# A change to a kernel

A Trainium2 kernel in raw Bass. Each change is traced through the code before it is run; then its result is given, and at the end why.

## The inputs

The reference program's inputs, by name, type and shape:

~~~text
x: float32 [32, 64, 256]
ctx_2048: float32 [32, 64, 256]
mask_BxS2_bf1: bool [32, 64]
L0_attn_wq: float32 [256, 256]
L0_attn_bq: float32 [256]
L0_attn_wk: float32 [256, 256]
L0_attn_bk: float32 [256]
L0_attn_wv: float32 [256, 256]
L0_attn_bv: float32 [256]
L0_attn_wo: float32 [256, 256]
L0_attn_bo: float32 [256]
L0_xattn_Wq: float32 [256, 256]
L0_xattn_Wk: float32 [256, 64]
L0_xattn_Wv: float32 [256, 64]
L0_xattn_Wo: float32 [256, 256]
L0_ffn_gate_w: float32 [8, 256]
L0_ffn_w_gate: float32 [8, 256, 176]
L0_ffn_w_up: float32 [8, 256, 176]
L0_ffn_w_down: float32 [8, 176, 256]
L0_ffn_shgate_w: float32 [256]
L0_ffn_shw_gate: float32 [256, 352]
L0_ffn_shw_up: float32 [256, 352]
L0_ffn_shw_down: float32 [352, 256]
~~~

## The kernel

This version passes the check below. Parts that the changes do not touch are left out, as marked.

~~~python
from contextlib import ExitStack
import numpy as np
import concourse.bass as bass
from concourse import mybir
F32 = mybir.dt.float32
U32 = mybir.dt.uint32
I32 = mybir.dt.int32
U8 = mybir.dt.uint8
BF16 = mybir.dt.bfloat16
F32R = mybir.dt.float32r
ALU = mybir.AluOpType
ACT = mybir.ActivationFunctionType
AX = mybir.AxisListType
P = 128
B, S, D = 32, 64, 256
TILES = B * S // P
KC = D // P
HEADS, DH = 16, 16
GROUPS = 4
SEQS = P // S
HALF = HEADS // 2
NE, H = 8, 176
HC = H // 2
HS = 352
HS_LAST = HS - 2 * P
ROUTE = NE + 1
SLOT_TILES = 2 * TILES + NE - 1
SPARE = SLOT_TILES * P + 2
# ... lines 29 to 44 stand in the diff
W_SHGATE = W_DOWN + NE * 2 * D
W_SHUP = W_SHGATE + KC * HS
W_SHDOWN = W_SHUP + KC * HS
W_END = W_SHDOWN + 3 * D
FIRST_SPLIT = 1
W_PARTS = 14
# ... lines 51 to 57 stand in the diff
def wait(eng, sem, count):
    if isinstance(count, int) and count <= 0:
        return
    eng.wait_ge(sem, count)
def has(t, ahead):
# ... lines 63 to 68 stand in the diff
            before[t]()
        body(t, t % 2)
    with eng.Fori(0, len(STEADY) // 2) as pair:
# ... lines 72 to 80 left out
def build(nc, a, out):
    with ExitStack() as ctx:
        def sb(name, shape, dt=F32):
            return ctx.enter_context(nc.sbuf_tensor(name, shape, dt))
# ... lines 85 to 92 left out
        consts = sb("consts", [P, sum(CONST_PARTS.values())])
        def part(packed, parts, name):
            at = 0
            for other, width in parts.items():
                if other == name:
                    return packed[:, at:at + width]
                at += width
        out_rows = part(consts, CONST_PARTS, "out_rows")
        spare_rows = part(consts, CONST_PARTS, "spare_rows")
        rev8 = part(consts, CONST_PARTS, "rev8")
        not_first = [part(consts, CONST_PARTS, f"not_first{b}").rearrange("p (e t) -> p e t", e=NE) for b in range(len(BATCHES))]
        iota_slot = part(consts, CONST_PARTS, "iota_slot")
# ... lines 105 to 111 stand in the diff
        zeros = sb("zeros", [P, ROW])
        w_hi = sb("w_hi", [P, W_ALL], F32R)
# ... lines 114 to 118 left out
        ve3 = sb("ve3", [P, 1])
        rs3 = sb("rs3", [P, TILES])
# ... lines 121 to 134 stand in the diff
        posf = sb("posf", [P, 2, TILES])
        pos = sb("pos", [P, TILES, 2], U32)
# ... lines 137 to 230 left out
        e_h = sb("e_h", [P, 2, H])
# ... lines 232 to 244 stand in the diff
            v_ready q1_ready qe_ready qf_ready kvs_mm kvs_ready numden_mm den_ready rden_ready o_ready oT_mm oT_ready
# ... lines 246 to 259 left out
        sm = {n: sem(n) for n in names.split()}
# ... lines 261 to 270 left out
        def _(sp):
# ... lines 272 to 287 left out
            next_ctx(1, 1)
# ... lines 289 to 294 stand in the diff
                sp.dma_start(w_stage[:, half, :], a["w_ffn"][:, bass.ds(c * W_PART, W_PART)]).then_inc(sm[f"w_part{half}"], 16)
# ... lines 296 to 307 left out
            def clear_end(e):
                end = sp.value_load(zend_i[0:1, e:e + 1], min_val=0, max_val=ZERO_ROW - P)
                sp.dma_start(xs_d[bass.ds(end, P), :], zeros[:, :]).then_inc(sm["ended"], 16)
# ... lines 311 to 315 left out
            sp.wait_ge(sm["starts_ready"], 1)
# ... lines 317 to 325 stand in the diff
            sp.wait_ge(sm["sent1"], 2 * 16 * BATCHES[1][1])
# ... lines 327 to 332 left out
            def store_out(t, n):
                sp.wait_ge(sm["comb_ready"], t // 2 + 1)
                sp.wait_ge(sm["x3_ready"], t + n)
# ... lines 336 to 345 left out
            sp.wait_ge(sm["stored"], 16 * (PAIRS + 1))
        @block.gpsimd
        def _(pool):
            nc.gpsimd.memset(neg_half[:, :], -0.5).then_inc(sm["consts_p"], 1)
            nc.gpsimd.memset(eps[:, :], LN_EPS).then_inc(sm["consts_p"], 1)
            pool.wait_ge(sm["consts_p"], 2)
            def rstd(mv, ve, rs, mv_sem, ve_sem, rs_sem, n):
                pool.wait_ge(mv_sem, n)
                nc.gpsimd.tensor_tensor(ve, mv, eps[:, :], ALU.add).then_inc(ve_sem, 1)
# ... lines 355 to 362 left out
            def rstd3(t):
# ... lines 364 to 367 left out
                nc.gpsimd.tensor_tensor(nb3[:, bass.ds(t, 1)], neg_mean3[:, :], rs3[:, bass.ds(t, 1)], ALU.mult).then_inc(sm["ln3_nb"], 1)
            def add_bo(t):
                pool.wait_ge(sm["ln1_done"], t + 1)
                xt = x_all[:, bass.ds(t, 1), :].rearrange("p t d -> p (t d)")
                nc.gpsimd.tensor_tensor(xt, xt, bo[:, :], ALU.add).then_inc(sm["xbo_ready"], 1)
            def score_bias(t):
                wait(pool, sm["sc_ready"], t)
                ko = spread(key_off[:, bass.ds(t, 1), :], 1, HEADS)
                nc.gpsimd.tensor_tensor(bias_t[:, :].rearrange("p (h k) -> p h k", h=HEADS),
                                        alibi[:, :].rearrange("p (h k) -> p h k", h=HEADS), ko,
                                        ALU.add).then_inc(sm["bias_ready"], 1)
# ... lines 379 to 383 left out
            def split_low(c, half):
                pool.wait_ge(sm["w_hi_ready"], c + 1)
                cols = bass.ds(c * W_PART, W_PART)
# ... lines 387 to 394 stand in the diff
                pool.wait_ge(sm["pos_ready"], b + 1)
                pool.wait_ge(sm["fields_ready"], b + 1)
                pool.wait_ge(sm["ids_ready"], 2)
                pool.wait_ge(sm["row_ready"], t + 1)
                for r in range(2):
                    nc.gpsimd.indirect_dma_start(
                        out=xs_d[:, :], out_offset=bass.IndirectOffsetOnAxis(ap=pos[:, t, r:r + 1], axis=0),
                        in_=x_send[:, t, :], in_offset=None).then_inc(sm[f"sent{b}"], 16)
            def body(t, q):
# ... lines 404 to 414 left out
                    rstd2(t)
# ... lines 416 to 421 stand in the diff
                pool.wait_ge(sm["w_out"], 16 * W_OUT)
# ... lines 423 to 425 left out
            attention_iterations(pool, body, TILES, {0: before_0, 1: before_1, 4: row_ids})
# ... lines 427 to 442 stand in the diff
                alone(pool, sm["pool_passed"])
# ... lines 444 to 448 left out
            def sum_y(k):
                pool.wait_ge(sm[f"y_in{k}"], 16)
                nc.gpsimd.tensor_tensor(yg[:, k, :, 0, :], yg[:, k, :, 0, :], yg[:, k, :, 1, :], ALU.add).then_inc(sm["ysum_ready"], 1)
# ... lines 452 to 454 left out
        def _(pe):
# ... lines 456 to 491 left out
            def query_kv(t):
                pe.wait_ge(sm["kvs_ready"], t + 1)
# ... lines 494 to 498 left out
                mm.then_inc(sm["numden_mm"], 1)
# ... lines 500 to 551 left out
            def transpose_probs(t):
                pe.wait_ge(sm["exp_ready"], t + 1)
                for b in range(8):
                    mm = T.transpose(ps[:, B0 + b // 4, (b % 4) * P:(b % 4 + 1) * P], sc[:, b * P:(b + 1) * P],
                                     ident[:, :])
                mm.then_inc(sm["prT_mm"], 1)
# ... lines 558 to 580 left out
            def transpose_x3(t):
                pe.wait_ge(sm["ln3_done"], t + 1)
                pe.wait_ge(sm["sc_ready"], min(t + 3, TILES) if isinstance(t, int) else t + 3)
                for k in range(KC):
                    mm = T.transpose(ps[:, B3, k * P:(k + 1) * P], xn3[:, k * P:(k + 1) * P], ident[:, :])
                mm.then_inc(sm["xT_mm"], 1)
            def router(t):
                pe.wait_ge(sm["xn3T_ready"], t + 1)
                if isinstance(t, int):
                    wait(pe, sm["logits_ready"], t)
                pe.wait_ge(sm["vbd_ready"], min(t + 4, TILES) if isinstance(t, int) else t + 4)
                for k in range(KC):
                    mm = T.matmul(ps[:, B2, 0:ROUTE], xn3T[:, k, :], w_route[:, k, :], start=(k == 0), stop=(k == KC - 1))
# ... lines 594 to 607 stand in the diff
                    T.matmul(ps[:, bank, 0:D], zeros[:, 0:P], zeros[:, 0:D], start=True, stop=True)
            def fill_warm(t, n):
                if isinstance(t, int) and t < 2:
                    keep_warm(A3, n)
            def body(t, q):
# ... lines 613 to 616 left out
                if has(t, 1):
# ... lines 618 to 623 stand in the diff
                    project_kv(t + 1)
# ... lines 625 to 665 left out
                return mm
# ... lines 667 to 673 stand in the diff
            def shared_half(bank, base, p, done):
                for k in range(KC):
                    mm = product(ps[:, bank, 0:HS], s_xh[:, p, k, :], s_xl[:, p, k, :], slice(0, P),
                                 slice(base + k * HS, base + (k + 1) * HS), k == 0, k == KC - 1)
                mm.then_inc(done, 1)
# ... lines 679 to 692 stand in the diff
                wait(pe, sm["s_hl_ready"], t)
                T.transpose(ps[:, bank, 0:P], s_h[:, p, 0:P], ident[:, :])
                T.transpose(ps[:, bank, P:2 * P], s_h[:, p, P:2 * P], ident[:, :])
                T.transpose(ps[0:HS_LAST, bank, 2 * P:3 * P], s_h[:, p, 2 * P:HS], ident[:, :]).then_inc(sm["hT_mm"], 1)
            def shared_down(t, p, bank=DN):
                pe.wait_ge(sm["s_hl_ready"], t + 1)
                wait(pe, sm["x3_ready"], t)
                for c in range(3):
                    rows = slice(0, P if c < 2 else HS_LAST)
                    mm = product(ps[:, bank, 0:D], s_hh[rows, p, c, :], s_hl[rows, p, c, :], rows,
                                 slice(W_SHDOWN + c * D, W_SHDOWN + (c + 1) * D), c == 0, c == 2)
                mm.then_inc(sm["s_down_mm"], 1)
# ... lines 705 to 707 left out
            transpose_x3(12)
            project_ctx(15, 1)
            project_q2(15)
# ... lines 711 to 749 stand in the diff
                shared_gate_up(t, t % 2)
                if t == DRAIN_SHARED + 1:
# ... lines 752 to 759 stand in the diff
                    shared_down(t - 2, t % 2)
# ... lines 761 to 793 left out
            pe.wait_ge(sm["s_h_ready"], EARLY_SHARED - 1)
# ... lines 795 to 798 left out
            for i in range(SLOT_TILES + 2):
                p = i % 2
                late = EARLY_SHARED + i - SLOT_TILES
# ... lines 802 to 812 left out
                if i == 2:
                    pe.wait_ge(sm["x3_ready"], EARLY_SHARED)
                    pe.wait_ge(sm["pos_ready"], 2)
# ... lines 816 to 836 left out
        def _(act):
# ... lines 838 to 852 left out
            def copy_xn2T(t):
                act.wait_ge(sm["xn2T_mm"], t + 1)
                wait(act, sm["q2_mm"], t)
                A.activation(xn2T[:, :, :].rearrange("p c t -> p (c t)"), ps[:, A0, 0:D], ACT.Copy).then_inc(sm["xn2T_ready"], 1)
# ... lines 857 to 867 left out
            def copy_oT(t):
                act.wait_ge(sm["oT_mm"], t + 1)
                wait(act, sm["attn_mm"], t)
                A.activation(oT[:, :, :].rearrange("p c t -> p (c t)"), ps[:, A1, 0:D], ACT.Copy).then_inc(sm["oT_ready"], 1)
            def copy_o2T(t):
                act.wait_ge(sm["o2T_mm"], t + 1)
                wait(act, sm["xo_mm"], t)
                A.activation(o2T[:, :, :].rearrange("p c t -> p (c t)"), ps[:, A3, 0:D], ACT.Copy).then_inc(sm["o2T_ready"], 1)
            def copy_xn1T(t):
                act.wait_ge(sm["xn1T_mm"], t + 1)
                wait(act, sm["q_mm"], t)
                A.activation(xn1T[:, :, :].rearrange("p c t -> p (c t)"), ps[:, A0, 0:D], ACT.Copy).then_inc(sm["xn1T_ready"], 1)
# ... lines 880 to 892 left out
            def ln3_norm(t):
                act.wait_ge(sm["ln3_nb"], t + 1)
                wait(act, sm["xT_mm"], t)
                normalise3(t, xn3[:, :]).then_inc(sm["ln3_done"], 1)
                normalise3(t, x_send[:, bass.ds(t, 1), 0:D].rearrange("p t d -> p (t d)")).then_inc(sm["row_ready"], 1)
            def route_exp(b):
                t0, n = BATCHES[b]
                act.wait_ge(sm["lgs_ready"], b + 1)
                A.activation(pe8[:, t0:t0 + n, :], lgs[:, t0:t0 + n, :], ACT.Exp).then_inc(sm["pe8_ready"], 1)
            def shared_gates(b):
                t0, n = BATCHES[b]
# ... lines 904 to 907 left out
                A.activation(sg4[:, T], sgt[:, T], ACT.Identity, bias=quarter[:, :], scale=0.25).then_inc(sm["sg4_ready"], 1)
# ... lines 909 to 921 left out
            def body(t, q):
# ... lines 923 to 933 left out
                if has(t, 0):
# ... lines 935 to 941 stand in the diff
                if has(t, 1):
# ... lines 943 to 960 left out
            def shared_x_high(t, p):
                act.wait_ge(sm["s_xT_mm"], t + 1)
                wait(act, sm["s_up_mm"], t - 1)
                A.activation(s_xh[:, p, :, :].rearrange("p c t -> p (c t)"), ps[:, TX, 0:D], ACT.Copy).then_inc(sm["s_xh_ready"], 1)
            def shared_tanh(t, bank):
                act.wait_ge(sm["s_gate_mm"], t + 1)
                wait(act, sm["s_gg_ready"], t)
                A.activation(s_th[:, :], ps[:, bank, 0:HS], ACT.Tanh, scale=0.5).then_inc(sm["s_th_ready"], 1)
            def sh_high(t, p, bank=HT):
                act.wait_ge(sm["hT_mm"], t + 1)
                wait(act, sm["s_down_mm"], t - 1)
                A.activation(s_hh[:, p, 0:2, :].rearrange("p c t -> p (c t)"), ps[:, bank, 0:2 * P], ACT.Copy)
# ... lines 973 to 979 stand in the diff
                    sh_high(t - 1, (t - 1) % 2)
            act.wait_ge(sm["kvs_mm"], TILES)
            act.wait_ge(sm["qf_ready"], TILES)
            act.wait_ge(sm["kvs_ready"], TILES)
# ... lines 984 to 987 left out
            v_block(15, 1)
            score_exp(14)
# ... lines 990 to 1016 stand in the diff
                act.wait_ge(sm["e_xT_mm"], i + 1)
# ... lines 1018 to 1045 left out
            for i in range(SLOT_TILES - 3, SLOT_TILES + 2):
                late = EARLY_SHARED + i - SLOT_TILES
                if i > SLOT_TILES:
                    copy_y(i - 2, (i - 2) % 4)
# ... lines 1050 to 1056 stand in the diff
                    slots_high(i + 2, i % 2)
                if i >= SLOT_TILES - 1:
                    shared_x_high(late + 1, (late + 1) % 2)
# ... lines 1060 to 1066 left out
        def _(v):
# ... lines 1068 to 1082 left out
            def ln1_norm(t):
                v.wait_ge(sm["ln1_rs"], t + 1)
                wait(v, sm["xn1T_mm"], t)
                V.tensor_scalar(xn1[:, :], xt(t), mv1[:, 0:1], rs1[:, :], ALU.subtract, ALU.mult).then_inc(sm["ln1_done"], 1)
            def k_v_bias(t):
                v.wait_ge(sm["kv_mm"], t + 1)
                wait(v, sm["kf_ready"], t)
                V.tensor_tensor(k1[:, :], ps[:, A2, 0:D], bkv[:, 0:D], ALU.add).then_inc(sm["k1_ready"], 1)
                wait(v, sm["kvs_mm"], t)
                V.tensor_tensor(vo[:, :, 0:32], ps[:, A2, D:2 * D].rearrange("p (g e) -> p g e", e=32),
                                bkv[:, D:2 * D].rearrange("p (g e) -> p g e", e=32), ALU.add).then_inc(sm["v_ready"], 1)
# ... lines 1094 to 1097 left out
            def q_feature(t):
                v.wait_ge(sm["qe_ready"], t + 1)
                wait(v, sm["numden_mm"], t)
# ... lines 1101 to 1104 left out
            def block_diagonal(t):
                v.wait_ge(sm["kvs_mm"], t + 1)
                wait(v, sm["numden_mm"], t)
# ... lines 1108 to 1115 left out
                last.then_inc(sm["kvs_ready"], 1)
            def divide(t):
                nd = ps[:, A1, 0:2 * (P + HALF)].rearrange("p (c n) -> p c n", c=2)
                v.wait_ge(sm["numden_mm"], t + 1)
                V.tensor_scalar(den[:, :, :], nd[:, :, P:P + HALF], DEN_EPS, None, ALU.add).then_inc(sm["den_ready"], 1)
# ... lines 1121 to 1124 left out
                V.tensor_tensor(o[:, :].rearrange("p (c h e) -> p c h e", c=2, e=DH),
                                nd[:, :, 0:P].rearrange("p c (h e) -> p c h e", e=DH),
                                spread(rden[:, :, :].rearrange("p c (h o) -> p c h o", o=1), 3, DH),
                                ALU.mult).then_inc(sm["o_ready"], 1)
            def residual1(t):
                v.wait_ge(sm["attn_mm"], t + 1)
                v.wait_ge(sm["xbo_ready"], t + 1)
                V.tensor_tensor(xt(t), ps[:, A1, 0:D], xt(t), ALU.add).then_inc(sm["x1_ready"], 1)
# ... lines 1133 to 1156 left out
            def scale_values(t):
# ... lines 1158 to 1162 left out
                V.tensor_tensor(o2[:, :].rearrange("p (h e) -> p h e", e=DH), nd[:, :, 0:DH],
                                spread(rsum[:, :].rearrange("p (h o) -> p h o", o=1), 2, DH), ALU.mult).then_inc(sm["o2_ready"], 1)
            def residual2(t):
                v.wait_ge(sm["xo_mm"], t + 1)
                V.tensor_tensor(xt(t), ps[:, A3, 0:D], xt(t), ALU.add).then_inc(sm["x2_ready"], 1)
# ... lines 1168 to 1176 left out
            def negate_mean3(t):
                v.wait_ge(sm["ln3_mv"], t + 1)
                wait(v, sm["ln3_nb"], t)
                V.tensor_scalar(neg_mean3[:, :], mv3[:, 0:1], -1.0, None, ALU.mult).then_inc(sm["neg_mean_ready"], 1)
            def keep_logits(t):
                v.wait_ge(sm["route_mm"], t + 1)
                V.tensor_copy(lg[:, bass.ds(t, 1), :].rearrange("p t e -> p (t e)"), ps[:, B2, 0:ROUTE]
                              ).then_inc(sm["logits_ready"], 1)
            step = [0]
            def chained(ins):
                step[0] += 1
                ins.then_inc(sm["routing"], 1)
                v.wait_ge(sm["routing"], step[0])
# ... lines 1190 to 1193 left out
            def tiles_of(b):
                t0, n = BATCHES[b]
                return slice(t0, t0 + n), n
            def choice(b, name):
                n, at = BATCHES[b][1], 0
# ... lines 1199 to 1204 left out
            def route_scores(b):
                T, n = tiles_of(b)
                v.wait_ge(sm["logits_ready"], T.stop)
                chained(V.tensor_reduce(choice(b, "nmx"), lg[:, T, 0:NE], AX.X, ALU.max))
                V.tensor_tensor(lgs[:, T, :], lg[:, T, 0:NE], by_expert(choice(b, "nmx")), ALU.subtract).then_inc(sm["lgs_ready"], 1)
            def route_softmax(b):
                T, n = tiles_of(b)
                v.wait_ge(sm["pe8_ready"], b + 1)
                chained(V.tensor_reduce(psum8[:, T], pe8[:, T, :], AX.X, ALU.add))
                chained(V.reciprocal(choice(b, "prec"), psum8[:, T]))
                chained(V.tensor_tensor(choices(b, "prob"), pe8[:, T, :], by_expert(choice(b, "prec")), ALU.mult))
            def route_top(b, r):
                T, n = tiles_of(b)
                prob, is_top, top = choices(b, "prob"), choices(b, "is_top"), tops[:, r, T]
                chained(V.tensor_reduce(top, prob, AX.X, ALU.max))
                chained(V.tensor_tensor(is_top, prob, by_expert(top), ALU.is_equal))
                chained(V.tensor_tensor(is_top, is_top, by_tile(rev8[:, :], n), ALU.mult))
            def route_expert(b, r):
                T, n = tiles_of(b)
                prob, is_top, top_e = choices(b, "prob"), choices(b, "is_top"), choice(b, "top_e")
# ... lines 1225 to 1229 left out
            def route_hot(b):
                t0, n = BATCHES[b]
                T, n = tiles_of(b)
                V.tensor_copy(hot_b[:, :, t0 * NE:(t0 + n) * NE], hot[:, :, T, :].rearrange("p r t e -> p r (t e)")
                              ).then_inc(sm["hotb_ready"], 1)
            def route_weights(b):
# ... lines 1236 to 1240 left out
                w_first = x_send[:, T, D + 1:D + 2].rearrange("p t o -> p (t o)")
                chained(V.tensor_tensor(w_first, total, tops[:, 0, T], ALU.mult))
# ... lines 1243 to 1264 stand in the diff
                V.tensor_copy(pos[:, T, :], posf[:, :, T].rearrange("p r t -> p t r")).then_inc(sm["pos_ready"], 1)
            def clear_rows():
                ends = upto[1][:, :, BATCHES[1][1]:].rearrange("p e o -> p (e o)")
                V.tensor_copy(zend_i[:, :], ends[0:1, :]).then_inc(sm["ends_ready"], 1)
            def slot_counts(b):
# ... lines 1270 to 1282 left out
            def full_taken():
                chained(V.memset(capped[:, 0:1], 0.0))
                chained(V.tensor_scalar(capped[:, 1:NE + 1], cum[:, :], float(FULL_SLOTS), None, ALU.min))
                chained(V.memset(taken[:, NE:NE + 1], 0.0))
                chained(V.tensor_tensor(taken[:, 0:NE], capped[:, 1:NE + 1], capped[:, 0:NE], ALU.subtract))
                chained(V.tensor_tensor(taken_step[:, :], taken[:, 1:NE + 1], taken[:, 0:NE], ALU.subtract))
            def slot_table(b):
# ... lines 1290 to 1304 left out
            def cross_constants():
# ... lines 1306 to 1310 left out
                V.tensor_scalar(key_off[:, :, :], mask_u8[:, :, :], -1.0, BIG, ALU.add, ALU.mult).then_inc(sm["consts_v"], 1)
                V.memset(ones_b[:, :], 1.0).then_inc(sm["consts_v"], 1)
# ... lines 1313 to 1315 left out
            def body(t, q):
# ... lines 1317 to 1322 stand in the diff
                    cross_constants()
# ... lines 1324 to 1329 left out
                if first:
# ... lines 1331 to 1336 stand in the diff
                if has(t, 2):
# ... lines 1338 to 1347 stand in the diff
                    scale_values(t - 2)
                if has(t, 0):
                    ln2_norm(t)
                if has(t, -1):
                    score_add(t - 1)
# ... lines 1353 to 1360 stand in the diff
            V.tensor_scalar(bkv[:, 0:D], bkv[:, 0:D], 1.0, None, ALU.add).then_inc(sm["consts_v"], 1)
            v.wait_ge(sm["heads_in"], 16)
            V.tensor_scalar(bq1[:, :], bq1[:, :], 1.0, None, ALU.add).then_inc(sm["consts_v"], 1)
            v.wait_ge(sm["consts_v"], HEAD_CONSTS)
            attention_iterations(v, body, TILES, {})
            def shared_x_low(t, p):
                v.wait_ge(sm["s_xh_ready"], t + 1)
                V.tensor_tensor(s_xl[:, p, :, :].rearrange("p c t -> p (c t)"), ps[:, TX, 0:D],
                                s_xh[:, p, :, :].rearrange("p c t -> p (c t)").bitcast(F32), ALU.subtract).then_inc(sm["s_xl_ready"], 1)
            def shared_h(t, p, gate, up):
                v.wait_ge(sm["s_th_ready"], t + 1)
                V.scalar_tensor_tensor(out=s_gg[:, :], in0=s_th[:, :], scalar=1.0, in1=ps[:, gate, 0:HS],
                                       op0=ALU.add, op1=ALU.mult).then_inc(sm["s_gg_ready"], 1)
                v.wait_ge(sm["s_gg_ready"], t + 1)
                v.wait_ge(sm["s_up_mm"], t + 1)
                wait(v, sm["hT_mm"], t - 1)
                V.scalar_tensor_tensor(out=s_h[:, p, :], in0=s_gg[:, :], scalar=sg4[:, bass.ds(t, 1)], in1=ps[:, up, 0:HS],
                                       op0=ALU.mult, op1=ALU.mult).then_inc(sm["s_h_ready"], 1)
            def sh_low(t, p, bank=HT):
                v.wait_ge(sm["s_hh_ready"], t + 1)
                V.tensor_tensor(s_hl[:, p, 0:2, :].rearrange("p c t -> p (c t)"), ps[:, bank, 0:2 * P],
                                s_hh[:, p, 0:2, :].rearrange("p c t -> p (c t)").bitcast(F32), ALU.subtract)
                V.tensor_tensor(s_hl[0:HS_LAST, p, 2, :], ps[0:HS_LAST, bank, 2 * P:3 * P],
                                s_hh[0:HS_LAST, p, 2, :].bitcast(F32), ALU.subtract).then_inc(sm["s_hl_ready"], 1)
            def residual3(t, bank=DN):
                v.wait_ge(sm["s_down_mm"], t + 1)
# ... lines 1387 to 1393 stand in the diff
                    sh_low(t - 1, (t - 1) % 2)
# ... lines 1395 to 1456 stand in the diff
                V.tensor_tensor(xl[:, p, :, :].rearrange("p c t -> p (c t)"), ps[:, EX + p, 0:D],
                                xh[:, p, :, :].rearrange("p c t -> p (c t)").bitcast(F32), ALU.subtract).then_inc(sm["e_xl_ready"], 1)
            def gate_half(i, p):
                v.wait_ge(sm["e_th_ready"], i + 1)
                V.scalar_tensor_tensor(out=e_gg[:, p, :], in0=e_th[:, p, :], scalar=1.0, in1=ps[:, EG + p, 0:H],
                                       op0=ALU.add, op1=ALU.mult).then_inc(sm["e_gg_ready"], 1)
            def up_half(i, p):
                v.wait_ge(sm["e_gg_ready"], i + 1)
                wait(v, sm["e_hT_mm"], i - 1)
                V.scalar_tensor_tensor(out=e_h[:, p, :], in0=e_gg[:, p, :], scalar=0.5, in1=ps[:, EG + p, H:2 * H],
                                       op0=ALU.mult, op1=ALU.mult).then_inc(sm["e_h_ready"], 1)
# ... lines 1468 to 1476 left out
            def id_and_weight(i):
                q = i % 4
                v.wait_ge(sm["second_ready"], i + 1)
                V.scalar_tensor_tensor(out=id_w[:, i, :], in0=xs[:, q, D + 2:D + 4], scalar=second[:, i:i + 1], in1=xs[:, q, D:D + 2],
                                       op0=ALU.mult, op1=ALU.add).then_inc(sm["id_w_ready"], 1)
# ... lines 1482 to 1517 left out
            def combine(k):
                v.wait_ge(sm["ysum_ready"], k + 1)
                v.wait_ge(sm["x3_ready"], 2 * k + 2)
# ... lines 1521 to 1535 left out
def kernel(**inputs):
# ... lines 1537 to 1544 left out
    pos = np.arange(P)
# ... lines 1546 to 1566 left out
    consts = {
        "out_rows": SPARE + np.arange(TILES)[None, :] // 2 * 4 * P + 4 * pos[:, None] + np.arange(TILES)[None, :] % 2 * 2,
        "spare_rows": 2 + np.arange(SLOT_TILES)[None, :] * P + pos[:, None],
        "rev8": np.tile(NE - np.arange(NE), (P, 1)),
        **{f"not_first{b}": np.tile(np.arange(NE * (n + 1)) % (n + 1) > 0, (P, 1)) for b, (_, n) in enumerate(BATCHES)},
        "base": np.tile(np.arange(NE) * REGION, (P, 1)),
# ... lines 1573 to 1579 stand in the diff
        assert out.shape == (P, sum(widths.values()))
        return np.ascontiguousarray(out)
    arrays = {
        "x": i["x"], "ctxT": np.ascontiguousarray(i["ctx_2048"].reshape(TILES, P, KC, P).transpose(3, 0, 2, 1)),
        "mask": np.ascontiguousarray(np.repeat(i["mask_BxS2_bf1"].view(np.uint8).reshape(TILES, SEQS, S).transpose(1, 0, 2), S, axis=0)),
        "ident": np.eye(P, dtype=np.float32),
# ... lines 1586 to 1591 stand in the diff
        "xw": chunks(np.concatenate([i["L0_xattn_Wk"]] * 2 + [i["L0_xattn_Wv"], i["L0_xattn_Wq"][:, q_cols]], 1)),
        "xw_last": chunks(np.concatenate([i["L0_xattn_Wo"][o_rows], i["L0_ffn_gate_w"].T, i["L0_ffn_shgate_w"][:, None]], 1)),
# ... lines 1594 to 1604 left out
~~~

## The check

Each version is built for the chip and then run in the instruction-level simulator with its race detector on. The run must end, and the outputs must be finite and agree with the reference within bounds. A version can fail by a data race, a semaphore race, a deadlock, NaN or inf, wrong values, a read of memory that it has not written, or a refusal by the build. The simulator fills memory that was never written with NaN and refuses most reads of bytes that still belong to an earlier tile.

## Change 1, to the kernel above

~~~diff
--- before.py
+++ after.py
@@ -29,16 +29,16 @@
 REGION = B * S + P
 ZERO_ROW = NE * REGION
 ROW = D + 5
-BATCHES = ((0, 12), (12, 4))
+BATCHES = ((0, 8), (8, 8))
 DRAIN_SHARED = 3
 EARLY_SHARED = 8
 FULL_SLOTS = (2 * BATCHES[0][1] * P - NE * (P - 1) + P - 1) // P
 PAIRS = TILES // 2
-CHOICE_PARTS = {"nmx": 1, "prec": 1, "prob": NE, "is_top": NE, "top_e": 1, "gap": 11, "sum": 1, "w_second": 1}
+CHOICE_PARTS = {"nmx": 1, "prec": 1, "prob": NE, "is_top": NE, "top_e": 1, "sum": 1, "w_second": 1}
 CHOICE_COLS = sum(CHOICE_PARTS.values())
 HEAD_PARTS = {"bq": KC, "own_head": HALF, "block_mask": P, "row_head": 2, "row_half": 2}
 CONST_PARTS = {"out_rows": TILES, "spare_rows": SLOT_TILES, "rev8": NE, "not_first0": NE * (BATCHES[0][1] + 1),
-               "not_first1": NE * (BATCHES[1][1] + 1), "base": NE, "base_tile": NE, "region_row": NE, "iota_slot": SLOT_TILES, "before": P}
+               "not_first1": NE * (BATCHES[1][1] + 1), "base": NE, "base_tile": NE, "region_row": NE, "iota_slot": SLOT_TILES}
 X_PARTS = {0: "x_first", 1: "x_second", 3: "x_third", 6: "x_rest"}
 W_GU = 0
 W_DOWN = W_GU + NE * KC * 2 * H
@@ -51,7 +51,8 @@
 WARM_UP = 7
 W_PART = -(-W_END // (2 * W_PARTS)) * 2
 W_ALL = W_PART * W_PARTS
-STEADY = range(6, TILES - 2)
+ROUTED = 12
+STEADY = range(6, ROUTED)
 LN_EPS = 1e-5
 DEN_EPS = 1e-8
 BIG = float(np.finfo(np.float32).max)
@@ -63,6 +64,8 @@
     return not isinstance(t, int) or 0 <= t + ahead < TILES
 def splits(t):
     return not isinstance(t, int) or 0 <= t - FIRST_SPLIT < W_PARTS
+def side(t):
+    return t % 2 if t >= EARLY_SHARED else (t + 1) % 2
 def attention_iterations(eng, body, last, before):
     for t in range(-1, STEADY.start):
         if t in before:
@@ -105,7 +108,6 @@
         base = part(consts, CONST_PARTS, "base")
         base_tile = part(consts, CONST_PARTS, "base_tile")
         region_row = part(consts, CONST_PARTS, "region_row")
-        before = part(consts, CONST_PARTS, "before")
         ones8 = sb("ones8", [P, NE])
         before_b = sb("before_b", [P, P], BF16)
         ones_b = sb("ones_b", [P, P], BF16)
@@ -121,14 +123,15 @@
         nb3 = sb("nb3", [P, TILES])
         xn3 = sb("xn3", [P, D])
         x_send = sb("x_send", [P, TILES, ROW])
+        before = x_send[:, TILES - 1, 0:P]
         lg = sb("lg", [P, TILES, NE + 1])
         lgs = sb("lgs", [P, TILES, NE])
         pe8 = sb("pe8", [P, TILES, NE])
         psum8 = sb("psum8", [P, TILES])
         hot = sb("hot", [P, 2, TILES, NE])
         tops = sb("tops", [P, 2, TILES])
-        choice1 = sb("choice1", [P, CHOICE_COLS * BATCHES[1][1]])
-        count1 = sb("count1", [P, NE * (2 * BATCHES[1][1] + 1)])
+        choice0 = sb("choice0", [P, CHOICE_COLS * BATCHES[0][1]])
+        count0 = sb("count0", [P, NE * (2 * BATCHES[0][1] + 1)])
         hot_b = sb("hot_b", [P, 2, TILES * NE], BF16)
         upto = [sb(f"upto{b}", [P, NE, n + 1]) for b, (_, n) in enumerate(BATCHES)]
         row_x = sb("row_x", [P, 2, TILES, NE])
@@ -232,13 +235,16 @@
         e_hl = sb("e_hl", [HC, 2, 2, P], F32R)
         e_y = sb("e_y", [P, 4, D])
         yg = sb("yg", [P, PAIRS, 2, 2, D])
+        late_scratch = yg[:, PAIRS - 1, :, :, :].rearrange("p n r d -> p (n r d)")
         xs_d = nc.dram_tensor("xs_rows", (ZERO_ROW + P, ROW), F32).ap()
         y_d = nc.dram_tensor("y_rows", (SPARE + 2 * B * S, D), F32).ap()
         ps = ctx.enter_context(nc.psum_tensor("ps", [P, 8, 512], F32))
         A0, A1, A2, A3, B0, B1, B2, B3 = range(8)
         TX, GT, UP, HT, DN, LG = 0, 1, 3, 5, 6, 7
-        RANKS = (A0, LG)
-        choice_of_batch = (ps[:, A2, :], choice1)
+        RANKS = ((A1, 2 * (P + HALF)), (LG, 0))
+        counts_at = CHOICE_COLS * BATCHES[1][1]
+        choice_of_batch = (choice0, late_scratch)
+        count_of_batch = (count0[:, :], late_scratch[:, counts_at:counts_at + NE * (2 * BATCHES[1][1] + 1)])
         EX, EG, EH, ED = 0, 2, 4, 6
         names = """x_first x_second x_third x_rest w_kv b_kv w_q w_cross w_last const_in ident_in heads_in mask_in ctx_in0 ctx_in1 w_out consts_v consts_p
             ln1_st ln1_mv ln1_ve ln1_rs ln1_done xn1T_mm xn1T_ready kv_mm q_mm k1_ready ke_ready kf_ready
@@ -289,6 +295,7 @@
             sp.dma_start(xw_last[:, :, :], a["xw_last"]).then_inc(sm["w_last"], 16)
             sp.dma_start(x_all[:, 6:TILES, :], x_d[:, 6:TILES, :]).then_inc(sm["x_rest"], 16)
             sp.dma_start(consts[:, :], a["consts"]).then_inc(sm["const_in"], 16)
+            sp.dma_start(before, a["before"]).then_inc(sm["const_in"], 16)
             sp.wait_ge(sm["zeros_ready"], 1)
             def next_weights(c, half):
                 wait(sp, sm["w_lo_ready"], c - 1)
@@ -317,9 +324,11 @@
             sp.wait_ge(sm["sent0"], 2 * 16 * BATCHES[0][1])
             for i in range(FULL_SLOTS):
                 load_slots(i, i % 4)
-                if i >= 4 and i - 4 < NE:
+                if i == 4:
                     sp.wait_ge(sm["ends_ready"], 1)
-                    clear_end(i - 4)
+                for e in range(2 * (i - 4), min(2 * (i - 3), NE)):
+                    if e >= 0:
+                        clear_end(e)
             sp.wait_ge(sm["starts_ready"], 2)
             sp.wait_ge(sm["zeroed"], 16)
             sp.wait_ge(sm["ended"], 16 * NE)
@@ -387,8 +396,8 @@
                 nc.gpsimd.tensor_tensor(w_lo[:, cols], w_stage[:, half, :], w_hi[:, cols].bitcast(F32),
                                         ALU.subtract).then_inc(sm["w_lo_ready"], 1)
             def row_ids():
-                pool.wait_ge(sm["const_in"], 16)
-                nc.gpsimd.tensor_copy(before_b[:, :], before[:, :]).then_inc(sm["consts_p"], 1)
+                pool.wait_ge(sm["const_in"], 32)
+                nc.gpsimd.tensor_copy(before_b[:, :], before).then_inc(sm["consts_p"], 1)
                 nc.gpsimd.tensor_copy(x_send[:, :, D:D + 1].rearrange("p t o -> p (t o)"), out_rows[:, :]).then_inc(sm["ids_ready"], 1)
                 nc.gpsimd.memset(x_send[:, :, D + 2:D + 3], 1.0).then_inc(sm["ids_ready"], 1)
             def send(t, b):
@@ -416,6 +425,8 @@
                 if splits(t):
                     pool.wait_ge(sm["ln2_done"], t + 1)
                     split_low(t - FIRST_SPLIT, 1 - q)
+                if isinstance(t, int) and t == TILES - 1:
+                    send(0, 0)
             nc.gpsimd.memset(zeros[:, :], 0.0).then_inc(sm["zeros_ready"], 1)
             rstd1(0)
             def before_0():
@@ -427,16 +438,17 @@
             subtract_max(TILES - 2)
             score_bias(TILES - 1)
             rstd3(TILES - 3)
-            send(0, 0)
             send(1, 0)
+            send(2, 0)
             subtract_max(TILES - 1)
             rstd3(TILES - 2)
-            send(2, 0)
-            send(3, 0)
+            for t in range(3, 6):
+                send(t, 0)
             rstd3(TILES - 1)
-            for b, (t0, n) in enumerate(BATCHES):
-                for t in range(max(t0, 4), t0 + n):
-                    send(t, b)
+            for t in range(6, 8):
+                send(t, 0)
+            for t in range(8, TILES):
+                send(t, 1)
             def scatter_out(i, q):
                 pool.wait_ge(sm["out_row_ready"], i + 1)
                 pool.wait_ge(sm["e_y_ready"], i + 1)
@@ -594,14 +606,14 @@
                 mm.then_inc(sm["route_mm"], 1)
             def ranks(b):
                 t0, n = BATCHES[b]
-                bank = RANKS[b]
+                bank, at = RANKS[b]
                 hots = slice(t0 * NE, (t0 + n) * NE)
                 pe.wait_ge(sm["consts_p"], 3)
                 pe.wait_ge(sm["hotb_ready"], b + 1)
                 for r in range(2):
-                    T.matmul(ps[:, bank, 0:n * NE], before_b[:, :], hot_b[:, r, hots], start=(r == 0), stop=(r == 1))
+                    T.matmul(ps[:, bank, at:at + n * NE], before_b[:, :], hot_b[:, r, hots], start=(r == 0), stop=(r == 1))
                 for r in range(2):
-                    mm = T.matmul(ps[:, bank, n * NE:2 * n * NE], ones_b[:, :], hot_b[:, r, hots], start=(r == 0), stop=(r == 1))
+                    mm = T.matmul(ps[:, bank, at + n * NE:at + 2 * n * NE], ones_b[:, :], hot_b[:, r, hots], start=(r == 0), stop=(r == 1))
                 mm.then_inc(sm["rank_mm"], 1)
             def keep_warm(bank, n):
                 for _ in range(n):
@@ -618,6 +630,9 @@
                     transpose_x(t + 1)
                 if has(t, -1):
                     project_q2(t - 1)
+                if isinstance(t, int) and t == ROUTED + 2:
+                    pe.wait_ge(sm["kvs_ready"], t + 1)
+                    ranks(0)
                 if has(t, 0):
                     query_kv(t)
                 if has(t, 1):
@@ -667,7 +682,6 @@
             def transpose_sx(t):
                 pe.wait_ge(sm["row_ready"], t + 1)
                 wait(pe, sm["s_xl_ready"], t)
-                wait(pe, sm["s_hl_ready"], min(t, DRAIN_SHARED))
                 for k in range(KC):
                     mm = T.transpose(ps[:, TX, k * P:(k + 1) * P], x_send[:, t, k * P:(k + 1) * P], ident[:, :])
                 mm.then_inc(sm["s_xT_mm"], 1)
@@ -679,14 +693,18 @@
             def shared_gate_up(t, p):
                 pe.wait_ge(sm["s_xl_ready"], t + 1)
                 wait(pe, sm["s_h_ready"], t - 1)
-                shared_half(GT + p, W_SHGATE, p, sm["s_gate_mm"])
-                shared_half(UP + p, W_SHUP, p, sm["s_up_mm"])
+                if t == DRAIN_SHARED:
+                    pe.wait_ge(sm["s_hl_ready"], DRAIN_SHARED)
+                if t == DRAIN_SHARED + 1:
+                    pe.wait_ge(sm["x3_ready"], DRAIN_SHARED)
+                shared_half(GT + side(t), W_SHGATE, p, sm["s_gate_mm"])
+                shared_half(UP + side(t), W_SHUP, p, sm["s_up_mm"])
             def drain_gate(t):
                 pe.wait_ge(sm["s_xl_ready"], t + 1)
-                wait(pe, sm["x3_ready"], t)
+                wait(pe, sm["s_hl_ready"], t)
                 shared_half(A1, W_SHGATE, t % 2, sm["s_gate_mm"])
             def drain_up(t):
-                wait(pe, sm["s_h_ready"], t)
+                wait(pe, sm["x3_ready"], t)
                 shared_half(A2, W_SHUP, t % 2, sm["s_up_mm"])
             def transpose_sh(t, p, bank=HT):
                 pe.wait_ge(sm["s_h_ready"], t + 1)
@@ -711,39 +729,36 @@
             router(12)
             pe.wait_ge(sm["x1_ready"], TILES)
             drain_gate(0)
-            ranks(0)
             transpose_probs(14)
             drain_up(0)
+            transpose_sx(1)
             probs_values(14, 0)
             scores(15, 0)
             scores(15, 1)
+            transpose_x3(13)
+            transpose_sh(0, 0, A1)
             transpose_o2(14)
+            router(13)
+            shared_down(0, 0, A2)
+            drain_gate(1)
             project_cross(14)
-            pe.wait_ge(sm["pos_ready"], 1)
-            transpose_sh(0, 0, A0)
-            shared_down(0, 0, A1)
-            transpose_sx(1)
-            transpose_x3(13)
-            drain_gate(1)
-            router(13)
+            drain_up(1)
+            transpose_sx(2)
             transpose_probs(15)
-            pe.wait_ge(sm["fields_ready"], 1)
-            drain_up(1)
+            transpose_sh(1, 1, A1)
             transpose_x3(14)
             probs_values(15, 1)
-            transpose_sh(1, 1, A0)
+            shared_down(1, 1, A2)
+            router(14)
+            drain_gate(2)
             transpose_o2(15)
-            router(14)
+            drain_up(2)
+            transpose_sx(3)
             project_cross(15)
-            shared_down(1, 1, A1)
-            transpose_sx(2)
-            drain_gate(2)
-            drain_up(2)
+            transpose_sh(2, 0, A1)
             transpose_x3(15)
-            transpose_sh(2, 0, A0)
+            shared_down(2, 0, A2)
             router(15)
-            shared_down(2, 0, A1)
-            transpose_sx(3)
             pe.wait_ge(sm["x2_ready"], TILES)
             pe.wait_ge(sm["logits_ready"], TILES)
             for t in range(DRAIN_SHARED, EARLY_SHARED):
@@ -752,8 +767,6 @@
                     ranks(1)
                 if t + 1 < EARLY_SHARED:
                     transpose_sx(t + 1)
-                if t == DRAIN_SHARED:
-                    pe.wait_ge(sm["x3_ready"], DRAIN_SHARED)
                 if t >= DRAIN_SHARED + 1:
                     transpose_sh(t - 1, (t - 1) % 2)
                 if t >= DRAIN_SHARED + 2:
@@ -935,7 +948,7 @@
                     copy_oT(t)
                 if has(t, 1):
                     k_exp(t + 1)
-                if isinstance(t, int) and t == TILES - 1:
+                if isinstance(t, int) and t == ROUTED:
                     route_exp(0)
                 if has(t, -2):
                     copy_prT(t - 2)
@@ -973,7 +986,7 @@
                 A.activation(s_hh[0:HS_LAST, p, 2, :], ps[0:HS_LAST, bank, 2 * P:3 * P], ACT.Copy).then_inc(sm["s_hh_ready"], 1)
             def shared(t, first, last):
                 if t < last:
-                    shared_tanh(t, GT + t % 2)
+                    shared_tanh(t, GT + side(t))
                 if t + 1 < last:
                     shared_x_high(t + 1, (t + 1) % 2)
                 if t - 1 >= first:
@@ -990,27 +1003,27 @@
             scale_q2(15)
             shared_gates(0)
             shared_tanh(0, A1)
+            ln3_norm(13)
             copy_prT(14)
-            ln3_norm(13)
-            copy_o2T(14)
-            sh_high(0, 0, A0)
             shared_x_high(1, 1)
             copy_xn3T(13)
+            sh_high(0, 0, A1)
+            copy_o2T(14)
             score_exp(15)
             shared_tanh(1, A1)
             ln3_norm(14)
+            shared_x_high(2, 0)
             copy_prT(15)
+            sh_high(1, 1, A1)
             copy_xn3T(14)
-            sh_high(1, 1, A0)
+            shared_tanh(2, A1)
             copy_o2T(15)
-            shared_x_high(2, 0)
-            shared_tanh(2, A1)
+            shared_x_high(3, 1)
+            sh_high(2, 0, A1)
             ln3_norm(15)
             copy_xn3T(15)
-            sh_high(2, 0, A0)
             route_exp(1)
             shared_gates(1)
-            shared_x_high(3, 1)
             for t in range(DRAIN_SHARED, EARLY_SHARED):
                 shared(t, DRAIN_SHARED, EARLY_SHARED)
             def slots_high(i, p):
@@ -1050,7 +1063,7 @@
                 if i < SLOT_TILES:
                     expert_tanh(i, i % 2)
                 else:
-                    shared_tanh(late, GT + late % 2)
+                    shared_tanh(late, GT + side(late))
                 if i <= SLOT_TILES:
                     h_high(i - 1, (i - 1) % 2)
                 if i + 2 < SLOT_TILES:
@@ -1243,22 +1256,27 @@
                 chained(V.tensor_tensor(choice(b, "w_second"), total, tops[:, 1, T], ALU.mult))
                 V.tensor_tensor(x_send[:, T, D + 3:D + 4].rearrange("p t o -> p (t o)"), choice(b, "w_second"), w_first, ALU.subtract
                                 ).then_inc(sm["fields_ready"], 1)
+            def in_tile(b):
+                n = BATCHES[b][1]
+                return count_of_batch[b][:, 0:n * NE + NE].rearrange("p (e t) -> p e t", e=NE)
+            def row_in(b):
+                n = BATCHES[b][1]
+                return count_of_batch[b][:, n * NE + NE:2 * n * NE + NE]
+            def keep_ranks(b):
+                n = BATCHES[b][1]
+                bank, at = RANKS[b]
+                v.wait_ge(sm["rank_mm"], b + 1)
+                chained(V.tensor_copy(in_tile(b)[:, :, 1:n + 1], ps[:, bank, at + n * NE:at + 2 * n * NE].rearrange("p (t e) -> p e t", e=NE)))
+                chained(V.tensor_copy(row_in(b), ps[:, bank, at:at + n * NE]))
             def route_rows(b):
                 T, n = tiles_of(b)
-                counts, own = n * NE, n * NE + NE
-                ranks = ps[:, RANKS[b], :]
-                scratch = ranks[:, 2 * counts:] if b == 0 else count1[:, :]
-                in_tile = scratch[:, 0:own].rearrange("p (e t) -> p e t", e=NE)
-                rowf = scratch[:, own:own + counts].rearrange("p (t e) -> p t e", e=NE)
+                rowf = row_in(b).rearrange("p (t e) -> p t e", e=NE)
                 start = base[:, :] if b == 0 else upto[b - 1][:, :, BATCHES[b - 1][1]:].rearrange("p e o -> p (e o)")
-                v.wait_ge(sm["rank_mm"], b + 1)
-                chained(V.tensor_copy(in_tile[:, :, 0:1].rearrange("p e o -> p (e o)"), start))
-                chained(V.tensor_copy(in_tile[:, :, 1:n + 1], ranks[:, counts:2 * counts].rearrange("p (t e) -> p e t", e=NE)))
+                chained(V.tensor_copy(in_tile(b)[:, :, 0:1].rearrange("p e o -> p (e o)"), start))
                 chained(V.tensor_tensor_scan(upto[b][:, :, :].rearrange("p e t -> p (e t)"),
                                              not_first[b][:, :, :].rearrange("p e t -> p (e t)"),
-                                             scratch[:, 0:own], 0.0, ALU.mult, ALU.add))
-                chained(V.tensor_tensor(rowf, ranks[:, 0:counts].rearrange("p (t e) -> p t e", e=NE),
-                                        upto[b][:, :, 0:n].rearrange("p e t -> p t e"), ALU.add))
+                                             count_of_batch[b][:, 0:n * NE + NE], 0.0, ALU.mult, ALU.add))
+                chained(V.tensor_tensor(rowf, rowf, upto[b][:, :, 0:n].rearrange("p e t -> p t e"), ALU.add))
                 for r in range(2):
                     chained(V.tensor_tensor(row_x[:, r, T, :], rowf, hot[:, r, T, :], ALU.mult))
                 chained(V.tensor_reduce(posf[:, :, T], row_x[:, :, T, :], AX.X, ALU.add))
@@ -1317,6 +1335,16 @@
                 first = isinstance(t, int) and t < 0
                 if has(t, 2) and not first:
                     ln1_stats(t + 2)
+                routing = t - ROUTED if isinstance(t, int) else -1
+                if routing == 0:
+                    route_scores(0)
+                if routing == 1:
+                    route_expert(0, 0)
+                if routing == 2:
+                    v.wait_ge(sm["numden_mm"], t + 1)
+                    keep_ranks(0)
+                if routing == 3:
+                    route_weights(0)
                 if has(t, 0):
                     divide(t)
                 if isinstance(t, int) and t == 0:
@@ -1331,6 +1359,17 @@
                     ln1_stats(t + 2)
                 if has(t, 1):
                     k_feature(t + 1)
+                if routing == 0:
+                    route_softmax(0)
+                    route_top(0, 0)
+                if routing == 1:
+                    route_top(0, 1)
+                    route_expert(0, 1)
+                    route_hot(0)
+                if routing == 2:
+                    route_rows(0)
+                if routing == 3:
+                    slot_counts(0)
                 if has(t, 0):
                     residual1(t)
                     ln2_stats(t)
@@ -1338,10 +1377,6 @@
                     ln1_norm(t + 2)
                 if has(t, -4):
                     keep_logits(t - 4)
-                routed = isinstance(t, int) and t == TILES - 1
-                if routed:
-                    route_scores(0)
-                    route_softmax(0)
                 if has(t, 1):
                     q_feature(t + 1)
                 if has(t, -2):
@@ -1353,8 +1388,6 @@
                     score_max(t - 1)
                 if has(t, 1):
                     block_diagonal(t + 1)
-                if routed:
-                    route_top(0, 0)
             ln1_stats(0)
             ln1_norm(0)
             v.wait_ge(sm["b_kv"], 16)
@@ -1387,7 +1420,7 @@
                 V.tensor_tensor(xt(t), ps[:, bank, 0:D], xt(t), ALU.add).then_inc(sm["x3_ready"], 1)
             def shared(t):
                 if t < EARLY_SHARED:
-                    shared_h(t, t % 2, GT + t % 2, UP + t % 2)
+                    shared_h(t, t % 2, GT + side(t), UP + side(t))
                 if t + 1 < EARLY_SHARED:
                     shared_x_low(t + 1, (t + 1) % 2)
                 if t - 1 >= DRAIN_SHARED:
@@ -1395,62 +1428,56 @@
                 if t - 2 >= DRAIN_SHARED:
                     residual3(t - 2)
             shared_x_low(0, 0)
-            route_expert(0, 0)
-            route_top(0, 1)
-            route_expert(0, 1)
-            route_hot(0)
+            full_taken()
             residual2(13)
             ln3_stats(13)
+            negate_mean3(13)
             keep_logits(12)
-            negate_mean3(13)
-            route_rows(0)
-            scale_values(14)
             v.wait_ge(sm["sg4_ready"], 1)
             shared_h(0, 0, A1, A2)
-            route_weights(0)
-            sh_low(0, 0, A0)
+            shared_x_low(1, 1)
+            scale_values(14)
             score_add(15)
             score_max(15)
+            sh_low(0, 0, A1)
+            keep_logits(13)
+            residual3(0, A2)
             residual2(14)
             ln3_stats(14)
-            residual3(0, A1)
-            shared_x_low(1, 1)
             negate_mean3(14)
-            slot_counts(0)
-            keep_logits(13)
             shared_h(1, 1, A1, A2)
-            full_taken()
+            shared_x_low(2, 0)
+            slot_table(0)
+            sh_low(1, 1, A1)
             scale_values(15)
-            sh_low(1, 1, A0)
+            residual3(1, A2)
             keep_logits(14)
+            shared_h(2, 0, A1, A2)
+            shared_x_low(3, 1)
             residual2(15)
             ln3_stats(15)
             negate_mean3(15)
-            residual3(1, A1)
-            shared_x_low(2, 0)
-            slot_table(0)
-            shared_h(2, 0, A1, A2)
+            sh_low(2, 0, A1)
+            residual3(2, A2)
             keep_logits(15)
             route_scores(1)
-            sh_low(2, 0, A0)
             route_softmax(1)
+            shared(3)
             route_top(1, 0)
-            residual3(2, A1)
-            shared_x_low(3, 1)
             route_expert(1, 0)
             route_top(1, 1)
             route_expert(1, 1)
             route_hot(1)
-            shared(3)
+            shared(4)
             route_weights(1)
-            shared(4)
+            keep_ranks(1)
             route_rows(1)
             clear_rows()
             shared(5)
             slot_counts(1)
-            v.wait_ge(sm["sg4_ready"], 2)
             shared(6)
             slot_table(1)
+            v.wait_ge(sm["sg4_ready"], 2)
             shared(7)
             def slots_low(i, p):
                 v.wait_ge(sm["e_xh_ready"], i + 1)
@@ -1573,7 +1600,6 @@
         "base_tile": np.tile(np.arange(NE) * (REGION // P), (P, 1)),
         "region_row": np.tile(np.array([REGION] * (NE - 1) + [ZERO_ROW]), (P, 1)),
         "iota_slot": np.tile(np.arange(SLOT_TILES), (P, 1)),
-        "before": pos[:, None] < pos[None, :],
     }
     def packed(parts, widths):
         out = np.concatenate([np.asarray(parts[n], np.float32) for n in widths], 1)
@@ -1586,6 +1612,7 @@
         "heads": packed(heads, HEAD_PARTS),
         "alibi": np.ascontiguousarray(alibi.reshape(P, HEADS * S)),
         "consts": packed(consts, CONST_PARTS),
+        "before": np.ascontiguousarray(pos[:, None] < pos[None, :], np.float32),
         "wq": chunks(i["L0_attn_wq"].T), "wkv": chunks(np.concatenate([i["L0_attn_wk"].T, i["L0_attn_wv"].T], 1)),
         "wo": chunks(i["L0_attn_wo"].T),
         "bkv": np.concatenate([i["L0_attn_bk"], i["L0_attn_bv"]]), "bo": i["L0_attn_bo"],
~~~

### Trace

1. The hunks in order:
- Constants: BATCHES becomes (0,8),(8,8); `gap` and the `before` column leave the packed parts; STEADY becomes range(6,12); `side(t)` is new.
- Buffers: `before` becomes x_send[:,15,0:128]; choice0 and count0 replace choice1 and count1; batch 1 scratch goes into yg pair 7; RANKS moves to A1 column 272 and LG column 0.
- SP: a second const_in DMA; two clear_end calls per trip.
- Pool: waits const_in 32; the sends are re-spread.
- PE: ranks(0) moves into iteration 14; the drain order and shared banks change.
- ACT: route_exp(0) moves to t=12; the drain is reordered.
- DVE: batch 0 routing moves into iterations 12 to 15; route_rows is split into keep_ranks and route_rows; the drain is reordered.
- Host: a separate `before` array.

2. Space and shapes. CHOICE_COLS is 1+1+8+8+1+1+1 = 21, so choice0 has 168 columns. count0 has 8*17 = 136. The old pair had 32*4+8*9 = 200 columns. Growth is 104 floats against 128 removed from consts; not_first stays at 72+72 = 144. In yg, 168+136 = 304 of 1024 columns are used. in_tile takes 0:72 and row_in 72:136, and `upto[0]` and `not_first0` have 72 each. All scan operands agree.

3. Is `before` overwritten early, or read early? The DMA fills x_send[:,15,0:128]. row_ids waits const_in 32, the full sum of both DMAs, then copies to before_b. The id writes touch columns 256 and 258. ACT writes tile 15 only in `ln3_norm(15)`, after ln3_nb 16, which Pool produces after its row_ids copy. PE waits consts_p 3, and its results lead DVE to ln3_stats(15), so completion of the copy is also ordered. Any const_in wait in left-out lines cannot be checked. The printed one is right.

4. Iteration 12. `route_scores(0)` waits logits_ready 8; keep_logits(t-4) through t=11 has stored tile 7. DVE then reaches k_feature(13), and ACT has issued k_exp(13) followed immediately by route_exp(0), which needs lgs_ready 1. DVE gave that at the top of the iteration. route_softmax(0) therefore adds no cycle.

5. Iteration 14, bank A1. numden covers columns 0:272; the ranks cover 272:336 and 336:400, inside 512. Can a start flag or collision damage live data? PE waits kvs_ready 15, given by block_diagonal(14) at the end of DVE iteration 13, after residual1(13) read A1. hotb_ready 1 came earlier in iteration 13. The second rank group clears bits only after the first group is complete; the Trainium skill's PSUM page says `first_mm` clears bits over the bank, not data. query_kv(14) follows in PE order. DVE waits numden_mm 15 before keep_ranks(0), so PE is not writing A1 during that read. The next A1 write needs o_ready, after divide(14). This closes.

6. `route_rows(0)` uses the saved copies and adds in place over the same access pattern, every step before the last chained. Iteration 15 supplies fields_ready 1 at its top, so Pool's `send(0, 0)` at the end of body(15) cannot block DVE.

7. SP loop. FULL_SLOTS = (2048-1016+127)//128 = 9. For i=0..3 every e is negative. i=4 clears 0,1; i=5 clears 2,3; i=6 clears 4,5; i=7 clears 6,7; i=8 gives an empty range. All eight are cleared and `ended` reaches 128. The wait on ends_ready at i=4 precedes every clear. sent0 and sent1 are each 2*16*8 = 256, matching eight tiles twice.

8. Pool sends: 0 in the loop, 1,2, then 3..5, then 6,7, then 8..15. Every tile occurs once with its own batch semaphore.

9. Drain, shared tile 0. PE puts gate in A1 after x1_ready 16 and up in A2. Batch 0's choices no longer live in A2. router(12) waited for vbd_ready 16; the cross-attention bank assignments themselves are left out. transpose_sx(1) writes A0 after s_xl_ready 1. transpose_sh(0) reuses A1 after s_h_ready 1, by which time tanh and both DVE halves have finished. shared_down(0) reuses A2 after s_hl_ready 1. This closes.

10. Drain, tile 1. gate waits s_hl_ready 1, so ACT and DVE have both read the A1 transpose. up waits x3_ready 1, after residual3(0) read A2. ACT reaches shared_tanh(1) after score_exp(15), which needs score_max(15), already ahead of DVE's shared_h(1). Pool's subtract_max(15) waits on no later DVE step. sh, down and residual3 then follow without a cycle.

11. Drain, tile 2. copy_o2T(15) stands after shared_tanh(2); PE issues gate(2) before transpose_o2(15), and project_cross(15) after. DVE shared_x_low(3) needs ACT shared_x_high(3), which needs PE transpose_sx(3), already issued. residual2(15) then gives rstd3(15) its input, while sh(2) precedes transpose_x3(15). down(2) waits for sh_low(2), which does not need router(15). This chain ends.

12. Early shared banks. side(3)=0 gives banks 1,3: the waits are s_hl_ready 3 and x2_ready 16. side(4)=1 gives banks 2,4: x3_ready 3 frees A2, and the finished cross work frees B0. Later trips reuse a pair two tiles later, after s_h_ready t-1. ranks(1) in bank 7 has logits_ready 16 behind it and hotb_ready 2 reached before DVE's shared(4), so no cycle appears.

13. Handover to the experts. side(7)=0 leaves tile 7 in banks 1,3, where it used 2,4 before. PE then waits only `s_h_ready, EARLY_SHARED - 1` = 7, which covers tile 6. If EX+1 = bank 1 is written before s_h_ready 8, it races with DVE's read. The lines after that wait, with the expert transposes and their own waits, are left out. The printed code shows neither the write's position nor its guard, so this remains the chief risk.

14. Late shared tiles: side(8)=0 equals 8%2, so PE, ACT and late callers using t%2 agree. sg4 columns below 8 need only batch 0; wait 2 now precedes shared(7), before any column from 8 up.

15. The yg scratch. Its printed uses end with route_rows(1), giving pos_ready 2, which sends of batch 1 await. The final y loads depend on those rows through the experts, so pair 7 is refilled later.

16. Weighing. No printed line gives a certain fault. The riskiest printed access is rank data in A1, closed by `v.wait_ge(sm["numden_mm"], t + 1)` and PE's kvs_ready wait. The unresolved item is a possible bank 1 data race at the expert handover. The forecast is a pass, held with moderate confidence.

Verdict before the run: it passes the check (chance of passing: 60 in 100).

### Result

The version failed with a data race.

~~~text
PsumBankConflict: PSUM bank conflict (core 0): PE WRITE(ps) and the earlier Activation READ(ps) both use PSUM bank 1, partitions 0-31, and nothing orders them: the earlier instruction is Activation instruction #356 and engine PE is only synchronized with Activation instructions through #355.
Prior Instruction I-7225 : ACT Activation wait:S[s_gg_ready]>=7 out=[dt.float32@s_th_set:[[352, 128], [1, 352]]] in=[dt.float32@ps_set+512:[[4096, 128], [1, 352]], 0, 0.5, 0] func=ActivationFunctionType.Tanh  update:S[s_th_ready]++1
Current Instruction I-3602 :  PE Matmult wait:S[xs_in1]>=16 out=[dt.float32@ps_set+512:[[4096, 128], [1, 128]]] in=[dt.float32@ident_set:[[128, 128], [1, 128]], dt.float32@xs_set+261:[[1044, 128], [1, 128]]] start_tensor_calc=True stop_tensor_calc=True is_transpose=True tile_size=(128, 128) tile_position=(0, 0) 
~~~

## Trying a fix

Step 13 found it: I-7225 is ACT's tile 7 tanh, whose `s_gg_ready` wait is 7, reading bank 1; I-3602 is PE's transpose of `xs` into EX + 1. The repair is `s_h_ready` 8, after tanh and both DVE reads.

~~~diff
--- before.py
+++ after.py
@@ -805,5 +805,5 @@
             pe.wait_ge(sm["slots_ready"], 1)
             transpose_slots(0, 0)
-            pe.wait_ge(sm["s_h_ready"], EARLY_SHARED - 1)
+            pe.wait_ge(sm["s_h_ready"], EARLY_SHARED)
             transpose_slots(1, 1)
             shared_down(EARLY_SHARED - 2, 0)
~~~

`s_h_ready` 8 follows the tanh and both DVE reads of tile 7, so banks 1 and 3 are free, also for late tile 8 on the same side. PE has already issued gate, up and ranks(1), and nothing printed before shared_h(7) on DVE needs an expert product, so no cycle appears. The wait likely precedes the transposes in the left-out lines. A later fault, such as one in the `yg` scratch, could still show; a pass is likelier. Chance of passing: 84 in 100.

The patched version passed the check.

The run confirms that count 8 closes the reported race and brings no deadlock under this check; the patched version was not run on a chip. It does not prove every reuse of banks 1 and 3 by itself. The forecast guessed that the wait precedes the left-out transposes. The patch's own context lines show that only half of this holds: `transpose_slots(0, 0)` stands before the wait, and `transpose_slots(1, 1)`, which writes bank 1, stands after it. The patch cures the fault and keeps the change. Slot 1's transpose now also waits for DVE's tile 7 read of bank 3, which bank 1 alone does not need: `s_gg_ready` 8 already follows both reads of bank 1. The transpose of slot 0 is not held back, and `shared_down(EARLY_SHARED - 2, 0)` needs `sh_low(6)`, which DVE runs after `shared_h(7)` in any case.

## Why change 1 failed

The Trainium skill's PSUM page gives the rule: a PE write that overlaps an ACT read of one bank and quadrant raises PSUM_COLLISION. A transpose that lands early would also destroy gate values still to be read. Before the change tile 7 used banks 2 and 4 and tile 6 held 1 and 3, so `EARLY_SHARED - 1` was enough to free bank 1. Nothing orders the two instructions on a chip either, so the collision can happen there (not run).

The trace in hindsight. Step 13 had the collision, but set it aside as unresolved, and step 16 forecast a pass because "No printed line gives a certain fault". The unchecked assumption was that some other wait guards tile 7. The printed count argues otherwise: `EARLY_SHARED - 1` before the slot loop fits the old parity exactly. The diff flipped the parity for tiles below 8 and left that count alone. The inference was available, though the transpose after the wait was printed only later, in the patch's context, and the patched version, which changes that count alone, passes.

Step 13 also named only DVE's read. ACT's tanh reads the same bank first, and that is the reported pair. Step 14's parity check covers tiles from 8 up and says nothing for tile 7, which shares its side with tile 8.

The counts in steps 2, 7 and 8 and the drain bank order in steps 9 to 12 hold on recount.

To carry over. When a change flips which PSUM bank an iteration uses, recheck at the handover every wait whose count names the last user of a bank. Here a count of 7 is enough for slot 1's transpose only while tile 7 stays out of bank 1.
